# A change to a kernel

A Trainium2 kernel in raw Bass. Each change is traced through the code before it is run; then its result is given, and at the end why.

## The inputs

From the reference program:

~~~python
kernel_name = 'mk_gnn_resnorm_d2_gnn_r8_460da1'
~~~

The reference program's inputs, by name, type and shape:

~~~text
x: float32 [12500, 64]
src: int32 [400000]
dst: int32 [400000]
edge_attr_3: float32 [400000, 3]
L0_gnn_g: float32 [64, 192]
L0_gnn_mu: float32 [3, 3]
L0_gnn_sigma: float32 [3, 3]
L0_gnn_root_w: float32 [64, 64]
L0_gnn_bias: float32 [64]
L1_gnn_W_self1: float32 [64, 64]
L1_gnn_W_neigh1: float32 [64, 64]
L1_gnn_b1: float32 [64]
L1_gnn_W_self2: float32 [64, 64]
L1_gnn_W_neigh2: float32 [64, 64]
L1_gnn_b2: float32 [64]
~~~

## The kernel

This version passes the check below. Parts that the changes do not touch are left out, as marked.

~~~python
from contextlib import ExitStack
import concourse.bass as bass
from concourse import mybir
F32 = mybir.dt.float32
I32 = mybir.dt.int32
I16 = mybir.dt.int16
F16 = mybir.dt.float16
BF16 = mybir.dt.bfloat16
ALU = mybir.AluOpType
ACT = mybir.ActivationFunctionType
AX_X = mybir.AxisListType.X
P = 128
D = 64
K = 3
A = 3
TN = 125
LN_EPS = 1e-5
SIGMA_EPS = 1e-14
def gnn_kernel(nc, x, src, dst, attr, g, mu, sigma, root_w, bias, w_self1, w_neigh1, b1,
               w_self2, w_neigh2, b2, out):
    N = x.shape[0]
    E = src.shape[0]
    NT = N // TN
    NB = E // P
    CH = 125
    BC = NB // CH
    SB = 5
    NS = BC // SB
# ... lines 29 to 56 stand in the diff
        def sb(name, shape, dt=F32):
            return ctx.enter_context(nc.sbuf_tensor(name, shape, dt))
        def ps(name, shape):
            return ctx.enter_context(nc.psum_tensor(name, shape, F32))
        def sem(name):
            return ctx.enter_context(nc.semaphore(name))
        src_col = sb("src_col", [P, NB], I16)
        dst_col = sb("dst_col", [P, NB], I16)
        w_now = sb("w_now", [P, 2, K, BC])
        key_col = sb("key_col", [P, PB + PAD])
# ... lines 67 to 99 stand in the diff
        t_nat = [wide[0:CH, j * BC * P:(j + 1) * BC * P] for j in range(3)]
# ... lines 101 to 122 stand in the diff
        bias_t = sb("bias_t", [P, 3, D])
# ... lines 124 to 131 stand in the diff
        ptr = [[ps(f"ptr{s}{h}", [P, 512]) for h in range(2)] for s in range(2)]
        pout = [ps(f"pout{s}", [P, 512]) for s in range(2)]
        s_load = sem("s_load")
        s_src = sem("s_src")
        s_attr = sem("s_attr")
        s_const = sem("s_const")
        s_pre = sem("s_pre")
        s_sq = sem("s_sq")
        s_wexp = sem("s_wexp")
        s_nat = [sem(f"s_nat{f}") for f in range(7)]
        s_wdram = sem("s_wdram")
        s_first = sem("s_first")
# ... lines 144 to 158 stand in the diff
        s_wt = sem("s_wt")
        s_wp = sem("s_wp")
        s_tab = sem("s_tab")
        s_v = sem("s_v")
        s_table = sem("s_table")
        common = ("idx", "gath0", "gath1", "gfree", "local", "oh", "ohused", "added")
        sage = ("done", "a0", "a1", "afree0", "afree1", "dense", "split", "splitv")
        passes = [{k: sem(f"s{p}_{k}") for k in common + more} for p, more in enumerate((
            ("wg", "w0", "w1", "done"), sage, sage, (), ()))]
        common = ("catv", "tr", "eva", "mm", "z", "fin")
        epis = [{k: sem(f"e{p}_{k}") for k in common + more} for p, more in enumerate((
            ("x0", "x1", "evv", "keep", "finv", "fina"), ("cata",), ("cata", "finv", "fina")))]
        s_out = sem("s_out")
        s_tick = sem("s_tick")
        s_tickv = sem("s_tickv")
        block = ctx.enter_context(nc.Block())
        FIELDS = 7
        EV = [(k, min(4, BC - k)) for k in range(0, BC, 4)]
# ... lines 177 to 183 stand in the diff
                body(i * 2, 0, i)
                body(i * 2 + 1, 1, i)
                if after:
                    after()
            if n % 2:
                body(n - 1, 0, n // 2)
        def counter(eng, name):
            r = eng.alloc_register(name)
            eng.reg_mov(r, 0)
            return r
        def within(v, lo, hi, why):
            return nc.s_assert_within(v, lo, hi, skip_runtime_bounds_check_because=why)
        def number(eng, j, lo, hi):
            return eng.value_load(num_i[0:1, j:j + 1], min_val=lo, max_val=hi)
        T_N, Q2, Q3, BAD = range(4)
# ... lines 199 to 205 left out
        def epilogue_act(act, n):
            e = epis[n]
            last = 2 * D if n == 0 else 0
            def group(c, s, i):
# ... lines 210 to 226 left out
            if n != 1:
# ... lines 228 to 230 left out
                act.activation(stat[0:TN, 2, :], stat[0:TN, 1, :], ACT.Sqrt, bias=eps_t[0:TN, :],
                               scale=1.0 / D).then_inc(e["fina"], 1)
        def epilogue_dve(dve, n, link):
# ... lines 234 to 239 left out
            def group(c, s, i):
# ... lines 241 to 263 left out
            if n == 0:
                dve.wait_ge(e["keep"], NG + 2)
                nc.vector.tensor_tensor(a, a, b, ALU.add).then_inc(e["finv"], 1)
                dve.wait_ge(e["fina"], 1)
                link(nc.vector.tensor_tensor(a, b, c, ALU.add))
            else:
                link(nc.vector.tensor_tensor(a, a, b, ALU.add))
                dve.sem_inc(e["finv"], 1)
            link(nc.vector.tensor_reduce(stat[0:TN, 0, :], a, AX_X, ALU.add))
            link(nc.vector.tensor_scalar(stat[0:TN, 0, :], stat[0:TN, 0, :], 1.0 / D, None, ALU.mult))
            nc.vector.tensor_tensor(a, a, stat[0:TN, 0, :, None].broadcast_to([TN, NT, D]), ALU.subtract).then_inc(e["finv"], 1)
            dve.wait_ge(e["fina"], 2 if n == 0 else 1)
            dve.wait_ge(e["finv"], 2)
            nc.vector.tensor_reduce(stat[0:TN, 1, :], b, AX_X, ALU.add).then_inc(e["finv"], 1)
            dve.wait_ge(e["fina"], 3 if n == 0 else 2)
# ... lines 279 to 285 stand in the diff
                with sp.Fori(0, n, 1) as t:
                    for h in range(2):
                        sp.wait_ge(m[f"afree{h}"], t + 1)
# ... lines 289 to 291 left out
        def split_act(act, n):
# ... lines 293 to 296 left out
            act.sem_inc(m["split"], 1)
            for k in range(K):
                if k:
                    act.wait_ge(m["splitv"], k)
                act.copy(split[0:TN, :, k, :], feat if k == 0 else rest).then_inc(m["split"], 1)
        def split_dve(n, link):
# ... lines 303 to 309 left out
            e.wait_ge(m["split"], K + 1)
        @block.sync
        def _(sp):
            nat = lambda a: a.rearrange("(q e) -> q e", q=CH)
            sp.dma_start(dst_nat.bitcast(I32), nat(dst)).then_inc(s_load, 16)
            sp.dma_start(attr_nat.rearrange("p e a -> p (e a)"),
                         attr.rearrange("(q e) a -> q (e a)", q=CH)).then_inc(s_attr, 16)
            sp.dma_start(src_nat.bitcast(I32), nat(src)).then_inc(s_src, 16)
# ... lines 318 to 322 left out
                sp.dma_start(t[0:D, :], a).then_inc(s_wt, 16)
                sp.dma_start(t[D:P, :], b).then_inc(s_wt, 16)
            sp.wait_ge(s_evv, (len(evs) + 1) // 2)
# ... lines 326 to 335 stand in the diff
                sp.dma_start(w_now[:, s], w_dram[:, :, bass.ds(c * BC, BC)]).then_inc(passes[0][f"w{s}"], 16)
            pairs(sp, CH, load_w)
            xg = x.rearrange("(t p) d -> p t d", p=TN)
            e = epis[0]
            def load_x(c, s, i):
                sp.wait_ge(e["tr"], c + 1)
                sp.wait_ge(e["keep"], c + 1)
                sp.dma_start(cat[0:TN, s, :, 3 * D:4 * D],
                             xg[:, bass.ds(c * GT, GT), :]).then_inc(e[f"x{s}"], 16)
            pairs(sp, NG, load_x)
            sp.wait_ge(epis[0]["fin"], 1)
            sp.dma_start(table1.rearrange("(t p) d -> p t d", p=TN), acc[0:TN, :, 0:D]).then_inc(s_table, 16)
            load_counts(sp, passes[1])
            sp.wait_ge(epis[1]["fin"], 1)
            sp.dma_start(table2.rearrange("(t p) d -> p t d", p=TN), acc[0:TN, :, 2 * D:3 * D]).then_inc(s_table, 16)
            load_counts(sp, passes[2])
            sp.wait_ge(epis[2]["fin"], 1)
            sp.dma_start(out.rearrange("(t p) d -> p t d", p=TN), acc[0:TN, :, 0:D]).then_inc(s_out, 16)
            sp.wait_ge(s_out, 16)
        @block.gpsimd
        def _(pool):
            nc.gpsimd.iota(iota[:], pattern=[[1, P]], base=0, channel_multiplier=0,
                           allow_small_or_imprecise_dtypes=True).then_inc(s_const, 1)
            nc.gpsimd.iota(pidx[:], pattern=[[1, 1]], base=0, channel_multiplier=1,
                           allow_small_or_imprecise_dtypes=True).then_inc(s_const, 1)
            nc.gpsimd.iota(tile_base[:], pattern=[[TN, NT]], base=0, channel_multiplier=0,
# ... lines 362 to 368 stand in the diff
                    pool.wait_ge(m["gfree"], c + 1)
                    pool.sem_inc(s_tick, 1)
                    nc.gpsimd.tensor_copy(idx[:, s, :], src_col[:, bass.ds((c + first) * BC, BC)]).then_inc(m["idx"], 1)
                    pool.wait_ge(m["idx"], c + 1)
                    pool.sem_inc(s_tick, 1)
# ... lines 374 to 386 left out
        def _(act):
# ... lines 388 to 393 left out
            for j in range(K * A):
                if j:
                    act.wait_ge(s_sq, 2 * j)
                act.activation(sq_nat, attr_nat[:, :, j % A], ACT.Square,
                               bias=consts[0:CH, 0, j:j + 1]).then_inc(s_sq, 1)
            act.wait_ge(s_sq, 2 * K * A)
            for k in range(K):
                act.activation(w_nat[:, k, :], w_nat[:, k, :], ACT.Exp).then_inc(s_nat[4 + k], 1)
            for n, (f, k, m) in enumerate(evs):
                if n % 2:
                    evacuate(act, n, f, k, m, s_eva)
# ... lines 405 to 431 stand in the diff
                    split_act(act, n)
        @block.tensor
        def _(pe):
# ... lines 435 to 441 stand in the diff
            for n, (f, k, m) in enumerate(evs):
                if k == 0:
                    pe.wait_ge(s_nat[f], 1)
                if n >= 4:
                    pe.wait_ge(s_eva if n % 2 else s_evv, (n - 4) // 2 + 1)
                for j in range(m):
                    nq = nats[f].shape[0]
                    t = pe.transpose(banks[n % 4][:, j * nq:(j + 1) * nq],
                                     nats[f][:, (k + j) * P:(k + j + 1) * P], ident[0:nq, 0:nq])
# ... lines 451 to 465 stand in the diff
                def chunk(c, s, i):
                    many = pe.value_load(win_tab[0:1, 1, bass.ds(c + first, 1)], min_val=1, max_val=NT)
                    with pe.Fori(0, many, 1):
                        w = within(pe.snap(windows), 0, NT * CH, "windows so far")
                        if n:
                            pe.wait_ge(m[f"gath{s}"], 16 * BC * (i + 1))
                        pe.wait_ge(m["added"], within(pe.snap(adds), 0, NT * CH, "sums so far") + 1)
                        for t in range(NS):
                            if n == 0:
                                pe.wait_ge(m["wg"], c * NS + t + 1)
                            pe.wait_ge(m["oh"], w * NS + t + 1)
                            for b in range(SB):
                                moving = wgath[:, t * SB + b, :] if n == 0 else gath[:, s, t * SB + b, :]
                                mm = pe.matmul(sums[0:TN, 0:width], onehot[:, t, b, 0:TN], moving,
                                               start=(t == 0 and b == 0), stop=(t == NS - 1 and b == SB - 1))
# ... lines 481 to 507 stand in the diff
                    q3 = number(pe, Q3, 1, NT // LP + 2)
                    tiles = number(pe, T_N, 0, MOST)
                    with pe.Fori(0, q3, 1):
                        t = within(pe.snap(tile_no), 0, NT, "tiles so far")
                        with pe.If(t < tiles):
                            pe.wait_ge(m["split"], 4)
                            pe.wait_ge(m["added"], within(pe.snap(adds), 0, NT * CH, "sums so far") + 1)
                            for h in range(2):
                                pe.wait_ge(m[f"a{h}"], t * 16 + 16)
                                for q in range(HALF * h, HALF * h + HALF):
                                    mm = pe.matmul(cells[:, 0:K * D], tile_a[0:TN, q, :], split[0:TN, q, :, :],
                                                   start=(q == 0), stop=(q == SQ - 1))
                                mm.then_inc(m[f"afree{h}"], 1)
                            pe.reg_add(adds, adds, 1)
# ... lines 522 to 537 stand in the diff
                def group(c, s, i):
                    if n:
# ... lines 540 to 559 left out
        def _(dve):
            chain = [0]
            def link(ins):
                chain[0] += 1
                ins.then_inc(s_v, 1)
                dve.wait_ge(s_v, chain[0])
# ... lines 566 to 568 left out
            link(nc.vector.tensor_scalar(consts[:, 0, :], musig[:, 0, :], -1.0, None, ALU.mult))
            link(nc.vector.tensor_tensor(consts[:, 1, :], musig[:, 1, :], musig[:, 1, :], ALU.mult))
            dve.wait_ge(s_const, 3)
# ... lines 572 to 579 stand in the diff
            nc.vector.tensor_copy(src_nat, src_nat.bitcast(I32)).then_inc(s_nat[0], 1)
            d0, d1, d2 = (t[0:PC] for t in t_nat)
            whole = d1.bitcast(I16)[:, 0:BC * P]
# ... lines 583 to 596 left out
            for f in (2, 3):
                dve.sem_inc(s_nat[f], 1)
            for j in range(K * A):
                k, a = divmod(j, A)
                dve.wait_ge(s_sq, 2 * j + 1)
                if a == 0:
                    nc.vector.tensor_scalar(w_nat[:, k, :], sq_nat, consts[0:CH, 3, j:j + 1], None,
                                            ALU.mult).then_inc(s_sq, 1)
                else:
                    nc.vector.scalar_tensor_tensor(w_nat[:, k, :], sq_nat, consts[0:CH, 3, j:j + 1],
                                                   w_nat[:, k, :], ALU.mult, ALU.add).then_inc(s_sq, 1)
# ... lines 608 to 618 stand in the diff
                link(nc.vector.tensor_scalar(unused, first_dst, group_first[0:TN, j:j + 1], None, ALU.is_lt,
# ... lines 620 to 629 stand in the diff
            link(nc.vector.tensor_scalar(sq_t[0:CH], span[0:CH], 1.0 / TN, None, ALU.mult))
            link(nc.vector.tensor_copy(spi[0:CH], sq_t[0:CH]))
            link(nc.vector.tensor_copy(sq_t[0:CH], spi[0:CH]))
# ... lines 633 to 640 left out
            nc.vector.tensor_scalar(win[0:CH, 1:2], win[0:CH, 1:2], 1.0, None, ALU.add).then_inc(s_wp, 1)
            for n, (f, k, m) in enumerate(evs):
                if n % 2 == 0:
# ... lines 644 to 713 stand in the diff
                dve.sem_inc(m["gfree"], 2)
                dve.sem_inc(m["added"], 1)
                def chunk(c, s, i):
                    tile0 = dve.value_load(win_tab[0:1, 0, bass.ds(c + first, 1)], min_val=0, max_val=NT - 1)
                    many = dve.value_load(win_tab[0:1, 1, bass.ds(c + first, 1)], min_val=1, max_val=NT)
                    if n == 0:
                        dve.wait_ge(m[f"w{s}"], 16 * (i + 1))
                        dve.wait_ge(m[f"gath{s}"], 16 * BC * (i + 1))
                        for t in range(NS):
                            sl = slice(t * SB, (t + 1) * SB)
                            w = w_now[:, s, :, sl].rearrange("p k b -> p b k")
                            nc.vector.tensor_tensor(
                                wgath[:, sl, 0:K * D].rearrange("p b (k d) -> p b k d", k=K),
                                gath[:, s, sl, :][:, :, None, :].broadcast_to([P, SB, K, D]),
                                w[:, :, :, None].broadcast_to([P, SB, K, D]), ALU.mult).then_inc(m["wg"], 1)
                        dve.wait_ge(m["wg"], c * NS + NS)
                        dve.sem_inc(m["gfree"], 1)
                    with dve.Fori(0, many, 1) as w:
                        k = within(dve.snap(windows), 0, NT * CH, "windows so far")
                        tile = within(tile0 + w, 0, NT - 1, "tile0 + many <= NT")
                        nc.vector.tensor_scalar(local[:], dst_col[:, bass.ds((c + first) * BC, BC)],
                                                tile_base[:, bass.ds(tile, 1)], None,
                                                ALU.subtract).then_inc(m["local"], 1)
                        dve.wait_ge(m["local"], k + 1)
                        for t in range(NS):
                            nc.vector.tensor_tensor(
                                onehot[:, t, :, 0:TN],
                                iota[:, None, 0:TN].broadcast_to([P, SB, TN]),
                                local[:, t * SB:(t + 1) * SB, None].broadcast_to([P, SB, TN]),
                                ALU.is_equal).then_inc(m["oh"], 1)
                        dve.wait_ge(m["ohused"], k * NS + NS)
                        dve.wait_ge(m["added"], within(dve.snap(adds), 0, NT * CH, "sums so far") + 1)
                        a = acc[0:TN, bass.ds(tile, 1), lo:lo + width].rearrange("p t d -> p (t d)")
                        nc.vector.tensor_tensor(a, sums[0:TN, 0:width], a, ALU.add).then_inc(m["added"], 1)
                        dve.reg_add(windows, windows, 1)
                        dve.reg_add(adds, adds, 1)
# ... lines 750 to 756 stand in the diff
                m = passes[n]
                def dense_adds():
                    q3 = number(dve, Q3, 1, NT // LP + 2)
                    tiles = number(dve, T_N, 0, MOST)
                    with dve.Fori(0, q3, 1):
                        t = within(dve.snap(tile_no), 0, NT, "tiles so far")
                        with dve.If(t < tiles):
                            tile = within(t, 0, NT - 1, "below tiles")
                            dve.wait_ge(m["afree1"], t + 2)
                            dve.wait_ge(m["added"], within(dve.snap(adds), 0, NT * CH, "sums so far") + 1)
                            nc.vector.tensor_reduce(dense_sum[0:TN, :],
                                                    cells[0:TN, 0:K * D].rearrange("p (k d) -> p d k", k=K),
                                                    AX_X, ALU.add).then_inc(m["dense"], 1)
                            dve.wait_ge(m["dense"], t + 1)
                            a = acc[0:TN, bass.ds(tile, 1), D:2 * D].rearrange("p t d -> p (t d)")
                            nc.vector.tensor_tensor(a, a, dense_sum[0:TN, :], ALU.add).then_inc(m["added"], 1)
# ... lines 773 to 778 left out
                else:
                    split_dve(n, link)
                    link(nc.vector.memset(acc[0:TN, :, D:2 * D], 0.0))
                    for h in range(2):
                        dve.sem_inc(m[f"afree{h}"], 1)
# ... lines 784 to 802 stand in the diff
def kernel(**inputs):
    import numpy as np
# ... lines 805 to 817 left out
~~~

## The check

Each version is built for the chip and then run in the instruction-level simulator with its race detector on. The run must end, and the outputs must be finite and agree with the reference within bounds. A version can fail by a data race, a semaphore race, a deadlock, NaN or inf, wrong values, a read of memory that it has not written, or a refusal by the build. The simulator fills memory that was never written with NaN and refuses most reads of bytes that still belong to an earlier tile.

## Change 1, to the kernel above

~~~diff
--- before.py
+++ after.py
@@ -29,28 +29,30 @@
     GT = 4
     NG = NT // GT
     assert NT * TN == N and NB * P == E and CH * BC == NB and NS * SB == BC and NG * GT == NT
-    PC = 50
+    PC = 61
     PB = PC * BC
     PAD = 3
     GN = 5
     TG = TN // GN
-    PAIRS = CH // 2
     GP = 21
     NGT = TN * GP
     SQ = N // TN
     CW = SQ * GN
     KEY = 512
-    EXACT = 2048
-    SAFE = EXACT // (2 * P)
+    GB = 3
+    GI = 5
+    SLOTS = 3
     HALF = SQ // 2
-    MOST = 60
-    STORED = MOST + -(-2 * PAIRS // TG)
+    MOST = 58
+    STORED = MOST + -(-CH * GI // TG)
     LP = (CH - PC) // 2
-    assert CW <= KEY and NGT >= PAIRS * (TG * NT // PAIRS + 2) and (LP + 1) * 2 > CH - PC
+    Q2_MAX = -(-MOST * TG // (GI * CH))
+    assert CW <= KEY and NGT >= CH * GI * Q2_MAX and (LP + 1) * 2 > CH - PC and TG % GI == 0
+    assert GI * GB % SLOTS == 0
     AW = K * D + 1
     table1 = nc.dram_tensor("table_x1", [N, D], F32).ap()
     w_dram = nc.dram_tensor("edge_weights", [P, K, NB], F32).ap()
-    group_dram = nc.dram_tensor("group_table", [2, NGT], I32).ap()
+    group_dram = nc.dram_tensor("group_table", [NGT], I32).ap()
     counts = nc.dram_tensor("counts", [STORED, TN, SQ, P], F16).ap()
     table2 = nc.dram_tensor("table_h", [N, D], F32).ap()
     with ExitStack() as ctx:
@@ -67,33 +69,41 @@
         sp_col = sb("sp_col", [P, PB + PAD])
         acc = sb("acc", [P, NT, AW])
         gath = sb("gath", [P, 2, BC, D])
-        wide = sb("wide", [P, SQ * K * D // 2])
+        TILE = SQ * P // 2
+        wide = sb("wide", [P, BC * AW + 2 * TILE + 1])
+        stored = wide[:, BC * AW + 1:BC * AW + 1 + 2 * TILE].bitcast(F16) \
+            .rearrange("p (j s d) -> p j s d", j=2, s=SQ)
+        tile_a = stored[:, 1]
         wgath = wide[:, 0:BC * AW].rearrange("p (b a) -> p b a", b=BC)
         w_col = wide[:, 0:K * NB].rearrange("p (k b) -> p k b", k=K)
-        split = wide[:].bitcast(BF16).rearrange("p (s k d) -> p s k d", s=SQ, k=K)
-        tile_a = sb("tile_a", [P, SQ, P], F16)
-        cell_oh = sb("cell_oh", [P, 2, KEY], F16)
-        sp_oh = sb("sp_oh", [P, 2, P], F16)
-        iota_h = sb("iota_h", [P, KEY], F16)
-        zero_h = sb("zero_h", [P, P], F16)
-        key_base = sb("key_base", [P, 1])
+        split = wide[:, 0:SQ * K * D // 2].bitcast(BF16).rearrange("p (s k d) -> p s k d", s=SQ, k=K)
+        cell_oh = sb("cell_oh", [P, SLOTS, CW], F16)
+        small = cell_oh[:].rearrange("p n c -> p (n c)")[:, 0:2 * (5 * NT + D)].bitcast(F32)
+        stat = small[:, 0:4 * NT].rearrange("p (j t) -> p j t", j=4)
+        rcount = small[:, 4 * NT:5 * NT]
+        dense_sum = small[:, 5 * NT:5 * NT + D]
+        sp_oh = sb("sp_oh", [P, GI, GB, TN], F16)
+        iota_h = sb("iota_h", [P, CW], F16)
+        key_base = sb("key_base", [P, GI])
+        key_rel = sb("key_rel", [P, GI, GB])
+        one_col = sb("one_col", [P, 1])
         group_first = sb("group_first", [P, GP + 1])
         below = sb("below", [P, GP + 1])
-        gtab = sb("gtab", [P, 3, GP])
-        gtab_i = sb("gtab_i", [P, 2, GP], I32)
-        cell_max = sb("cell_max", [P, 2])
-        bad_col = sb("bad_col", [P, 1])
-        row = sb("row", [1, 3, P])
+        gtab = sb("gtab", [P, GP])
+        gtab_i = sb("gtab_i", [P, GP], I32)
+        bad_col = sb("bad_col", [P, 2])
         num = sb("num", [1, 8])
         num_i = sb("num_i", [1, 8], I32)
-        dense_sum = sb("dense_sum", [P, D])
         onehot = sb("onehot", [P, NS, SB, P])
+        flat_oh = onehot[:].rearrange("p n b c -> p (n b c)")
+        row = flat_oh[0:1, 0:4 * P].rearrange("o (j c) -> o j c", j=4)
+        steps = flat_oh[0:1, 4 * P:5 * P]
         idx = sb("idx", [P, 2, BC], I32)
         local = sb("local", [P, BC])
         acc_flat = acc[:].rearrange("p t a -> p (t a)")
         attr_nat = acc_flat[0:CH, 0:A * BC * P].rearrange("p (e a) -> p e a", a=A)
         w_nat = acc_flat[0:CH, A * BC * P:2 * A * BC * P].rearrange("p (k e) -> p k e", k=K)
-        ab = tile_a[:].rearrange("p s d -> p (s d)").bitcast(F32)
+        ab = wide[:, BC * AW + 1 + TILE:BC * AW + 1 + 2 * TILE]
         dst_nat = ab[0:CH, 0:BC * P]
         src_nat = ab[0:CH, BC * P:2 * BC * P]
         sq_nat = onehot[:].rearrange("p n b c -> p (n b c)")[0:CH, 0:BC * P]
@@ -101,22 +111,20 @@
         gflat = gath[:].rearrange("p s b d -> p (s b d)")
         first_dst = gflat[0:TN, 0:PB]
         unused = gflat[0:TN, BC * P // 2:BC * P // 2 + PB]
-        group_tab = acc[TN:TN + 1].rearrange("o t a -> o (t a)")[:, 0:2 * NGT].bitcast(I32) \
-            .rearrange("o (j g) -> o j g", j=2)
+        group_tab = acc[TN:TN + 1].rearrange("o t a -> o (t a)")[:, 0:NGT].bitcast(I32)
         assert 2 * A * BC * P <= NT * AW and PB <= BC * P // 2
         musig = sb("musig", [P, 2, K * A])
         consts = sb("consts", [P, 4, K * A])
         iota = sb("iota", [P, P])
         pidx = sb("pidx", [P, 1])
         ident = sb("ident", [P, P])
-        later = sb("later", [P, P])
         tile_base = sb("tile_base", [P, NT])
         span = sb("span", [P, 2])
         spi = sb("spi", [P, 2], I32)
         sq_t = sb("sq_t", [P, 2])
         fix = sb("fix", [P, 2])
         win = sb("win", [P, 2])
-        win_tab = sb("win_tab", [1, 3, P], I32)
+        win_tab = sb("win_tab", [1, 2, P], I32)
         cat = wide[:, 0:2 * GT * 2 * P].rearrange("p (s t c) -> p s t c", s=2, t=GT)
         catT = onehot[:].rearrange("p n b c -> p (n b c)")[:, 0:4 * GT * TN] \
             .rearrange("p (s h t q) -> p s h t q", s=2, h=2, t=GT)
@@ -124,8 +132,6 @@
         w0 = sb("w0", [P, 2, D])
         w1 = sb("w1", [P, D])
         w2 = sb("w2", [P, D])
-        rcount = sb("rcount", [P, NT])
-        stat = sb("stat", [P, 4, NT])
         eps_t = sb("eps_t", [P, 1])
         sums = ps("sums", [P, 512])
         cells = ps("cells", [P, 512])
@@ -144,15 +150,15 @@
         s_gdram = sem("s_gdram")
         s_gtab = sem("s_gtab")
         s_base = sem("s_base")
-        s_cready = sem("s_cready")
+        s_rel = sem("s_rel")
+        s_cell = sem("s_cell")
+        s_abs = sem("s_abs")
+        s_sp = sem("s_sp")
+        s_stored = sem("s_stored")
         s_cused = sem("s_cused")
-        s_cells = sem("s_cells")
         s_evac = sem("s_evac")
         s_aout = sem("s_aout")
-        s_cmax = sem("s_cmax")
         s_start = sem("s_start")
-        s_flag = sem("s_flag")
-        s_high = sem("s_high")
         s_tr = sem("s_tr")
         s_evv = sem("s_evv")
         s_eva = sem("s_eva")
@@ -177,7 +183,9 @@
         evs = [(f, k, m) for f in range(FIELDS) for k, m in EV]
         nats = [src_nat, dst_nat, t_nat[2][0:PC], t_nat[0][0:PC]] + [w_nat[:, k, :] for k in range(K)]
         cols = [src_col[:], dst_col[:], key_col[:, 0:PB], sp_col[:, 0:PB]] + [w_col[:, k, :] for k in range(K)]
-        firsts = [pout[0], pout[1], cells]
+        firsts = [pout[0], pout[1], cells, sums]
+        FB = 512 // PC
+        group_cells = [cells, pout[0], pout[1], ptr[0][0], ptr[0][1]]
         banks = [ptr[0][0], ptr[0][1], ptr[1][0], ptr[1][1]]
         def pairs(eng, n, body, after=None):
             with eng.Fori(0, n // 2, 1) as i:
@@ -279,7 +287,7 @@
             link(nc.vector.reciprocal(stat[0:TN, 3, :], stat[0:TN, 2, :]))
             nc.vector.tensor_tensor(a, a, stat[0:TN, 3, :, None].broadcast_to([TN, NT, D]), ALU.mult).then_inc(e["fin"], 1)
         def load_counts(sp, m):
-            sp.wait_ge(s_flag, 2)
+            sp.wait_ge(s_tab, 1)
             with sp.If(number(sp, BAD, 0, 1) < 1):
                 sp.wait_ge(m["split"], 1)
                 n = number(sp, T_N, 1, MOST)
@@ -326,10 +334,9 @@
             sp.wait_ge(s_eva, len(evs) // 2)
             sp.dma_start(w_dram, w_col).then_inc(s_wdram, 16)
             sp.wait_ge(s_gtab, 1)
-            for j in range(2):
-                sp.dma_start(group_dram[j].rearrange("(q g) -> q g", q=TN), gtab_i[0:TN, j, :]).then_inc(s_gdram, 16)
-            sp.wait_ge(s_gdram, 32)
-            sp.dma_start(group_tab, group_dram.rearrange("(o j) g -> o j g", o=1)).then_inc(s_gdram, 16)
+            sp.dma_start(group_dram.rearrange("(q g) -> q g", q=TN), gtab_i[0:TN, :]).then_inc(s_gdram, 16)
+            sp.wait_ge(s_gdram, 16)
+            sp.dma_start(group_tab, group_dram.rearrange("(o g) -> o g", o=1)).then_inc(s_gdram, 16)
             sp.wait_ge(s_wdram, 16)
             def load_w(c, s, i):
                 sp.wait_ge(passes[0]["gfree"], c + 1)
@@ -362,7 +369,7 @@
                            allow_small_or_imprecise_dtypes=True).then_inc(s_const, 1)
             nc.gpsimd.iota(group_first[0:TN, :], pattern=[[GN, GP + 1]], base=0, channel_multiplier=GN * GP,
                            allow_small_or_imprecise_dtypes=True).then_inc(s_const, 1)
-            nc.gpsimd.iota(iota_h[:], pattern=[[1, KEY]], base=0, channel_multiplier=0,
+            nc.gpsimd.iota(iota_h[:], pattern=[[1, CW]], base=0, channel_multiplier=0,
                            allow_small_or_imprecise_dtypes=True).then_inc(s_const, 1)
             def gather_chunks(m, n, first, many):
                 def gather(c, s, i):
@@ -405,27 +412,52 @@
             act.wait_ge(s_evv, (len(evs) + 1) // 2)
             act.wait_ge(s_eva, len(evs) // 2)
             act.wait_ge(s_start, 1)
-            column, tile_no, group_no = (counter(act, x) for x in ("column", "tile_no", "group_no"))
+            act.wait_ge(s_gdram, 32)
+            column, tile_no, half, group_no = (
+                counter(act, x) for x in ("column", "tile_no", "half", "group_no"))
+            first_block = [act.alloc_register(f"act_first{u}") for u in range(GI)]
             def store_groups():
-                q2 = number(act, Q2, 1, NGT // PAIRS)
+                q2 = number(act, Q2, 1, Q2_MAX)
                 with act.Fori(0, q2, 1):
-                    g = within(act.snap(group_no), 0, NGT, "as many groups as PAIRS * q2")
-                    j = within(act.snap(column), 0, TN - GN, "cleared at the end of a tile")
-                    act.wait_ge(s_cells, g + 1)
-                    act.copy(tile_a[0:TN, :, bass.ds(j, GN)],
-                             cells[0:TN, 0:CW].rearrange("p (s j) -> p s j", j=GN)).then_inc(s_evac, 1)
-                    act.reg_add(group_no, group_no, 1)
-                    act.reg_add(column, column, GN)
-                    with act.If(j >= TN - GN):
+                    g = within(act.snap(group_no), 0, NGT - GI, "GI * CH * q2 groups")
+                    j = within(act.snap(column), 0, TN - GI * GN, "cleared at the end of a tile")
+                    s = within(act.snap(half), 0, 1, "0 and 1 in turn")
+                    act.reg_load(first_block, group_tab[0:1, bass.ds(g, GI)])
+                    def source_one_hots(u):
+                        b = within(act.snap(first_block[u]), 0, PB - 1, "a block")
+                        act.wait_ge(s_cused, (g + u) * GB + GB)
+                        for i in range(GB):
+                            act.activation(sp_oh[:, u, i, :], iota_h[:, 0:TN], ACT.Abs,
+                                           bias=sp_col[:, bass.ds(b + i, 1)], scale=-1.0).then_inc(s_abs, 1)
+                        act.wait_ge(s_abs, (g + u) * GB + GB)
+                        act.activation(sp_oh[:, u], sp_oh[:, u], ACT.Relu, bias=one_col[:],
+                                       scale=-1.0).then_inc(s_sp, 1)
+                    def evacuate_cells(u):
+                        act.wait_ge(s_cused, (g + u) * GB + GB + GI * GB)
+                        act.copy(stored[0:TN, bass.ds(s, 1), :, bass.ds(j + u * GN, GN)]
+                                 .rearrange("p o s j -> p (o s) j"),
+                                 group_cells[u][0:TN, 0:CW].rearrange("p (s j) -> p s j", j=GN)).then_inc(s_evac, 1)
+                    source_one_hots(0)
+                    act.wait_ge(s_aout, within(act.snap(tile_no), 0, STORED - 1, "tiles begun") * 16 + 16)
+                    for u in range(1, GI):
+                        source_one_hots(u)
+                        evacuate_cells(u - 1)
+                    evacuate_cells(GI - 1)
+                    act.reg_add(group_no, group_no, GI)
+                    act.reg_add(column, column, GI * GN)
+                    with act.If(j >= TN - GI * GN):
                         t = within(act.snap(tile_no), 0, STORED - 1, "as many tiles as groups / TG")
-                        act.wait_ge(s_evac, g + 2)
+                        act.wait_ge(s_evac, g + 2 * GI)
                         act.dma_start(counts[bass.ds(t, 1)].rearrange("o p s d -> (o p) s d"),
-                                      tile_a[0:TN]).then_inc(s_aout, 16)
-                        act.wait_ge(s_aout, t * 16 + 16)
+                                      stored[0:TN, bass.ds(s, 1)].rearrange("p o s d -> p (o s) d")).then_inc(s_aout, 16)
                         act.reg_mov(column, 0)
                         act.reg_add(tile_no, tile_no, 1)
-            with act.Fori(0, PAIRS, 1):
+                        act.reg_mov(half, 1 - s)
+            with act.Fori(0, CH, 1):
                 store_groups()
+            act.wait_ge(s_evac, within(act.snap(group_no), 0, NGT, "groups so far") + GI)
+            act.wait_ge(s_aout, within(act.snap(tile_no), 0, STORED, "tiles so far") * 16 + 32)
+            act.sem_inc(s_stored, 1)
             for n in range(3):
                 epilogue_act(act, n)
                 if n < 2:
@@ -435,7 +467,7 @@
             pe.wait_ge(s_v, 4)
             pe.wait_ge(s_nat[1], 1)
             for k in range(BC):
-                t = pe.matmul(firsts[k // 10][0:TN, k % 10 * PC:(k % 10 + 1) * PC],
+                t = pe.matmul(firsts[k // FB][0:TN, k % FB * PC:(k % FB + 1) * PC],
                               dst_nat[0:PC, k * P:k * P + 1].broadcast_to([PC, TN]), ident[0:PC, 0:PC],
                               start=True, stop=True)
             t.then_inc(s_first, 1)
@@ -451,15 +483,16 @@
                 t.then_inc(s_tr, 1)
             pe.wait_ge(s_wp, 1)
             for o, c, r in ((sums[0:1, 0:P], win[0:CH, 0:1], ident), (sums[0:1, P:2 * P], win[0:CH, 1:2], ident),
-                            (sums[0:1, 2 * P:3 * P], win[0:CH, 1:2], later), (sums[0:1, 3 * P:4 * P], sq_t[0:CH, 1:2], ident),
+                            (sums[0:1, 2 * P:3 * P], sq_t[0:CH, 1:2], ident),
                             (cells[0:1, 0:P], span[0:CH, 0:1], ident), (cells[0:1, P:2 * P], span[0:CH, 1:2], ident),
-                            (cells[0:1, 2 * P:3 * P], bad_col[0:CH, :], ident)):
+                            (cells[0:1, 2 * P:3 * P], bad_col[0:CH, 0:1], ident),
+                            (cells[0:1, 3 * P:4 * P], bad_col[0:CH, 1:2], ident)):
                 t = pe.matmul(o[:, 0:CH], c, r[0:CH, 0:CH], start=True, stop=True)
             t.then_inc(s_wp, 1)
             pe.wait_ge(s_tab, 1)
-            windows, adds, pair_no, group_no, tile_no = (
-                counter(pe, x) for x in ("pe_windows", "pe_adds", "pe_pairs", "pe_groups", "pe_tiles"))
-            def sum_chunks(m, n, first, number_of, after=None):
+            windows, adds, group_no, tile_no = (
+                counter(pe, x) for x in ("pe_windows", "pe_adds", "pe_groups", "pe_tiles"))
+            def sum_chunks(m, n, first, number_of, after_chunk=None, after_pair=None):
                 width = AW if n == 0 else D
                 pe.reg_mov(windows, 0)
                 pe.reg_mov(adds, 0)
@@ -481,27 +514,24 @@
                             mm.then_inc(m["ohused"], 1)
                         pe.reg_add(windows, windows, 1)
                         pe.reg_add(adds, adds, 1)
-                pairs(pe, number_of, chunk, after)
-            pe.wait_ge(s_gdram, 48)
+                    if after_chunk:
+                        after_chunk()
+                pairs(pe, number_of, chunk, after_pair)
+            pe.wait_ge(s_gdram, 32)
             pe.wait_ge(s_start, 1)
             def count_groups():
-                q2 = number(pe, Q2, 1, NGT // PAIRS)
+                q2 = number(pe, Q2, 1, Q2_MAX)
                 with pe.Fori(0, q2, 1):
-                    g = within(pe.snap(group_no), 0, NGT - 1, "as many groups as PAIRS * q2")
-                    n2 = pe.value_load(group_tab[0:1, 1, bass.ds(g, 1)], min_val=1, max_val=PB)
-                    pe.wait_ge(s_evac, g + 1)
-                    pe.wait_ge(s_cready, within(pe.snap(pair_no), 0, PB + NGT, "pairs so far") * 4 + 2)
-                    pe.matmul(cells[0:TN, 0:CW], zero_h[:, 0:TN], iota_h[:, 0:CW], start=True, stop=False)
-                    with pe.Fori(0, n2, 1):
-                        k = within(pe.snap(pair_no), 0, PB + NGT, "pairs so far")
-                        for u in range(2):
-                            pe.wait_ge(s_cready, k * 4 + 2 * u + 2)
-                            pe.matmul(cells[0:TN, 0:CW], sp_oh[:, u, 0:TN], cell_oh[:, u, 0:CW],
-                                      start=False, stop=False).then_inc(s_cused, 1)
-                        pe.reg_add(pair_no, pair_no, 1)
-                    pe.matmul(cells[0:TN, 0:CW], zero_h[:, 0:TN], iota_h[:, 0:CW],
-                              start=False, stop=True).then_inc(s_cells, 1)
-                    pe.reg_add(group_no, group_no, 1)
+                    g = within(pe.snap(group_no), 0, NGT - GI, "GI * CH * q2 groups")
+                    for u in range(GI):
+                        pe.wait_ge(s_evac, g + u + 1)
+                        pe.wait_ge(s_sp, g + u + 1)
+                        for i in range(GB):
+                            n = u * GB + i
+                            pe.wait_ge(s_cell, g * GB + n + 2)
+                            pe.matmul(group_cells[u][0:TN, 0:CW], sp_oh[:, u, i, :], cell_oh[:, n % SLOTS, :],
+                                      start=(i == 0), stop=(i == GB - 1)).then_inc(s_cused, 1)
+                    pe.reg_add(group_no, group_no, GI)
             for n in range(3):
                 m = passes[n]
                 def dense_tiles():
@@ -522,16 +552,12 @@
                             pe.reg_add(tile_no, tile_no, 1)
                 if n == 0:
                     sum_chunks(m, n, 0, CH, count_groups)
-                    pe.wait_ge(m["done"], 1)
-                    pe.wait_ge(s_evac, within(pe.snap(group_no), 0, NGT, "groups so far") + 1)
-                    pe.matmul(cells[0:1, 0:TN], cell_max[0:TN, 0:1], ident[0:TN, 0:TN],
-                              start=True, stop=True).then_inc(s_high, 1)
+                    pe.wait_ge(s_stored, 1)
                 else:
-                    pe.wait_ge(s_flag, 2)
                     with pe.If(number(pe, BAD, 0, 1) > 0):
                         sum_chunks(passes[2 + n], n, 0, PC)
                     pe.reg_mov(tile_no, 0)
-                    sum_chunks(m, n, PC, CH - PC, dense_tiles)
+                    sum_chunks(m, n, PC, CH - PC, None, dense_tiles)
                 e = epis[n]
                 pe.wait_ge(s_wt, 16 * 11)
                 weights = [[w0[:, 0, :], w0[:, 1, :]], [w1[:]], [w2[:]]][n]
@@ -572,8 +598,7 @@
             nc.vector.tensor_scalar(consts[:, 2, :], consts[:, 1, :], SIGMA_EPS, -2.0, ALU.add, ALU.mult)
             nc.vector.memset(eps_t[:], LN_EPS)
             link(nc.vector.tensor_scalar(ident[:], iota[:], pidx[:, 0:1], None, ALU.is_equal))
-            nc.vector.reciprocal(consts[:, 3, :], consts[:, 2, :])
-            link(nc.vector.tensor_scalar(later[:], iota[:], pidx[:, 0:1], None, ALU.is_gt))
+            link(nc.vector.reciprocal(consts[:, 3, :], consts[:, 2, :]))
             dve.wait_ge(s_load, 16)
             nc.vector.tensor_copy(dst_nat, dst_nat.bitcast(I32)).then_inc(s_nat[1], 1)
             dve.wait_ge(s_src, 16)
@@ -608,11 +633,11 @@
             dve.wait_ge(s_sq, 2 * K * A)
             fall = sq_nat[:, 0:BC * P - 1]
             link(nc.vector.tensor_tensor(fall, dst_nat[:, 0:BC * P - 1], dst_nat[:, 1:BC * P], ALU.is_gt))
-            link(nc.vector.tensor_reduce(bad_col[0:CH], fall, AX_X, ALU.max))
+            link(nc.vector.tensor_reduce(bad_col[0:CH, 0:1], fall, AX_X, ALU.max))
             dve.wait_ge(s_first, 1)
-            for j in range(0, BC, 10):
-                c = min(10, BC - j) * PC
-                nc.vector.tensor_copy(first_dst[:, j * PC:j * PC + c], firsts[j // 10][0:TN, 0:c])
+            for j in range(0, BC, FB):
+                c = min(FB, BC - j) * PC
+                nc.vector.tensor_copy(first_dst[:, j * PC:j * PC + c], firsts[j // FB][0:TN, 0:c])
             dve.wait_ge(s_const, 5)
             link(nc.vector.memset(gtab[:], 0.0))
             for j in range(GP + 1):
@@ -620,10 +645,9 @@
                                              ALU.add, accum_out=below[0:TN, j:j + 1]))
             link(nc.vector.tensor_scalar(below[0:TN, :], below[0:TN, :], -1.0, 0.0, ALU.add, ALU.max))
             lo_b, hi_b = below[0:TN, 0:GP], below[0:TN, 1:GP + 1]
-            link(nc.vector.tensor_tensor(gtab[0:TN, 1, :], hi_b, lo_b, ALU.subtract))
-            link(nc.vector.tensor_scalar(gtab[0:TN, 1, :], gtab[0:TN, 1, :], 0.5, 1.1, ALU.mult, ALU.add))
-            link(nc.vector.tensor_copy(gtab_i[0:TN, 0, :], lo_b))
-            nc.vector.tensor_copy(gtab_i[0:TN, 1, :], gtab[0:TN, 1, :]).then_inc(s_gtab, 1)
+            link(nc.vector.tensor_tensor(gtab[0:TN, :], hi_b, lo_b, ALU.subtract))
+            link(nc.vector.tensor_reduce(bad_col[0:TN, 1:2], gtab[0:TN, :], AX_X, ALU.max))
+            nc.vector.tensor_copy(gtab_i[0:TN, :], lo_b).then_inc(s_gtab, 1)
             dve.wait_ge(s_nat[1], 1)
             nc.vector.tensor_reduce(span[0:CH, 0:1], dst_nat, AX_X, ALU.min)
             link(nc.vector.tensor_reduce(span[0:CH, 1:2], dst_nat, AX_X, ALU.max))
@@ -644,70 +668,72 @@
                     evacuate(dve, n, f, k, m, s_evv)
             dve.wait_ge(s_wp, 2)
             link(nc.vector.tensor_copy(win_tab[0:1, :, 0:CH],
-                                       sums[0:1, 0:3 * P].rearrange("o (j c) -> o j c", j=3)[:, :, 0:CH]))
+                                       sums[0:1, 0:2 * P].rearrange("o (j c) -> o j c", j=2)[:, :, 0:CH]))
             link(nc.vector.tensor_copy(row[0:1, :, 0:CH],
-                                       cells[0:1, 0:3 * P].rearrange("o (j c) -> o j c", j=3)[:, :, 0:CH]))
-            link(nc.vector.tensor_reduce(num[0:1, 4:5], sums[0:1, 3 * P:3 * P + PC], AX_X, ALU.max))
+                                       cells[0:1, 0:4 * P].rearrange("o (j c) -> o j c", j=4)[:, :, 0:CH]))
+            link(nc.vector.tensor_reduce(num[0:1, 4:5], sums[0:1, 2 * P:2 * P + PC], AX_X, ALU.max))
             link(nc.vector.tensor_scalar(num[0:1, 0:1], num[0:1, 4:5], 1.0, None, ALU.add))
             link(nc.vector.tensor_scalar(num[0:1, 7:8], num[0:1, 0:1], float(MOST), None, ALU.is_gt))
             link(nc.vector.tensor_scalar(num[0:1, 0:1], num[0:1, 0:1], float(MOST), None, ALU.min))
-            link(nc.vector.tensor_scalar(num[0:1, 1:2], num[0:1, 0:1], float(TG) / PAIRS, 1.3, ALU.mult, ALU.add))
-            link(nc.vector.tensor_scalar(num[0:1, 2:3], num[0:1, 0:1], 1.0 / LP, 1.3, ALU.mult, ALU.add))
+            for k, per in ((1, GI * CH / TG), (2, float(LP))):
+                link(nc.vector.tensor_scalar(steps[:], iota[0:1, :], per, None, ALU.mult))
+                link(nc.vector.tensor_scalar(steps[:], steps[:], num[0:1, 0:1], None, ALU.is_lt,
+                                             ALU.add, accum_out=num[0:1, k:k + 1]))
             link(nc.vector.tensor_tensor(row[0:1, 0, 0:CH - 1], row[0:1, 1, 0:CH - 1], row[0:1, 0, 1:CH], ALU.is_gt))
             link(nc.vector.tensor_reduce(num[0:1, 5:6], row[0:1, 0, 0:CH - 1], AX_X, ALU.max))
             link(nc.vector.tensor_reduce(num[0:1, 6:7], row[0:1, 2, 0:CH], AX_X, ALU.max))
             link(nc.vector.tensor_tensor(num[0:1, 3:4], num[0:1, 5:6], num[0:1, 6:7], ALU.max))
             link(nc.vector.tensor_tensor(num[0:1, 3:4], num[0:1, 3:4], num[0:1, 7:8], ALU.max))
-            link(nc.vector.tensor_copy(num_i[0:1, 0:3], num[0:1, 0:3]))
-            nc.vector.tensor_copy(num_i[0:1, 3:4], num[0:1, 3:4]).then_inc(s_tab, 1)
+            link(nc.vector.tensor_reduce(num[0:1, 5:6], row[0:1, 3, 0:TN], AX_X, ALU.max))
+            link(nc.vector.scalar_tensor_tensor(num[0:1, 3:4], num[0:1, 5:6], float(GB - 1), num[0:1, 3:4],
+                                                ALU.is_gt, ALU.max))
+            link(nc.vector.tensor_scalar(num[0:1, 6:7], num[0:1, 3:4], -1.0, 1.0, ALU.mult, ALU.add))
+            link(nc.vector.tensor_tensor(num[0:1, 0:1], num[0:1, 0:1], num[0:1, 6:7], ALU.mult))
+            nc.vector.tensor_copy(num_i[0:1, 0:4], num[0:1, 0:4]).then_inc(s_tab, 1)
             dve.wait_ge(s_tab, 1)
             dve.wait_ge(s_evv, (len(evs) + 1) // 2)
             dve.wait_ge(s_eva, len(evs) // 2)
+            dve.wait_ge(s_wdram, 16)
             nc.vector.memset(key_col[:, PB:PB + PAD], -1.0)
             nc.vector.memset(sp_col[:, PB:PB + PAD], 0.0)
-            nc.vector.memset(tile_a[:, :, TN:P], 0.0)
-            nc.vector.memset(zero_h[:], 0.0)
-            nc.vector.memset(key_base[:], 0.0)
-            link(nc.vector.memset(cell_max[:], 0.0))
+            nc.vector.memset(stored[:, 1, :, TN:P], 0.0)
+            nc.vector.memset(one_col[:], 1.0)
+            for u in range(GI):
+                nc.vector.memset(key_base[:, u:u + 1], float(u * KEY))
+            link(nc.vector.memset(stored[:, 0, :, TN:P], 0.0))
             dve.sem_inc(s_start, 1)
-            dve.sem_inc(s_evac, 1)
-            dve.sem_inc(s_cused, 2)
+            dve.sem_inc(s_evac, GI)
+            dve.sem_inc(s_cused, GI * GB)
+            dve.sem_inc(s_cell, 1)
             dve.sem_inc(s_base, 1)
-            dve.sem_inc(s_cmax, 1)
-            dve.wait_ge(s_gdram, 48)
+            dve.sem_inc(s_aout, 32)
+            dve.wait_ge(s_gdram, 32)
             dve.wait_ge(s_wdram, 16)
-            adds, windows, pair_no, group_no, tile_no, high_no = (
-                counter(dve, x) for x in ("adds", "windows", "pairs", "groups", "tiles", "high"))
+            adds, windows, group_no, bases, tile_no = (
+                counter(dve, x) for x in ("adds", "windows", "groups", "bases", "tiles"))
+            first_block = [dve.alloc_register(f"dve_first{u}") for u in range(GI)]
             def one_hots():
-                q2 = number(dve, Q2, 1, NGT // PAIRS)
-                with dve.Fori(0, q2, 1):
-                    g = within(dve.snap(group_no), 0, NGT - 1, "as many groups as PAIRS * q2")
-                    b0 = dve.value_load(group_tab[0:1, 0, bass.ds(g, 1)], min_val=0, max_val=PB - 1)
-                    n2 = dve.value_load(group_tab[0:1, 1, bass.ds(g, 1)], min_val=1, max_val=PB)
-                    with dve.Fori(0, n2, 1) as j:
-                        dve.wait_ge(s_base, g + 1)
-                        k = within(dve.snap(pair_no), 0, PB + NGT, "pairs so far")
-                        for u in range(2):
-                            b = within(b0 + j * 2 + u, 0, PB + PAD - 1, "the last block of a group, and two more")
-                            dve.wait_ge(s_cused, k * 2 + u + 1)
-                            nc.vector.tensor_scalar(sp_oh[:, u, 0:TN], iota_h[:, 0:TN], sp_col[:, bass.ds(b, 1)],
-                                                    None, ALU.is_equal).then_inc(s_cready, 1)
-                            nc.vector.tensor_scalar(cell_oh[:, u, 0:CW], iota_h[:, 0:CW], key_base[:],
-                                                    key_col[:, bass.ds(b, 1)], ALU.add, ALU.is_equal).then_inc(s_cready, 1)
-                        dve.reg_add(pair_no, pair_no, 1)
-                    with dve.If(n2 > SAFE):
-                        h = within(dve.snap(high_no), 0, NGT, "at most one to a group") * 2
-                        dve.wait_ge(s_evac, g + 2)
-                        dve.wait_ge(s_cmax, h + 1)
-                        nc.vector.tensor_reduce(cell_max[0:TN, 1:2], cells[0:TN, 0:CW], AX_X, ALU.max).then_inc(s_cmax, 1)
-                        dve.wait_ge(s_cmax, h + 2)
-                        nc.vector.tensor_tensor(cell_max[0:TN, 0:1], cell_max[0:TN, 0:1], cell_max[0:TN, 1:2],
-                                                ALU.max).then_inc(s_cmax, 1)
-                        dve.reg_add(high_no, high_no, 1)
-                    dve.wait_ge(s_cready, within(dve.snap(pair_no), 0, PB + NGT, "pairs so far") * 4)
-                    nc.vector.tensor_scalar(key_base[:], key_base[:], float(KEY), None, ALU.add).then_inc(s_base, 1)
-                    dve.reg_add(group_no, group_no, 1)
-            def add_chunks(m, n, first, number_of, after=None):
+                q2 = number(dve, Q2, 1, Q2_MAX)
+                with dve.Fori(0, q2, 1) as it:
+                    g = within(dve.snap(group_no), 0, NGT - GI, "GI * CH * q2 groups")
+                    dve.reg_load(first_block, group_tab[0:1, bass.ds(g, GI)])
+                    dve.wait_ge(s_cell, g * GB + 1)
+                    dve.wait_ge(s_base, within(dve.snap(bases), 0, NGT // GI, "times so far") + 1)
+                    for u in range(GI):
+                        b = within(dve.snap(first_block[u]), 0, PB - 1, "a block")
+                        nc.vector.tensor_scalar(key_rel[:, u, :], key_col[:, bass.ds(b, GB)], key_base[:, u:u + 1],
+                                                None, ALU.subtract).then_inc(s_rel, 1)
+                    dve.wait_ge(s_rel, g + GI)
+                    nc.vector.tensor_scalar(key_base[:], key_base[:], float(GI * KEY), None, ALU.add).then_inc(s_base, 1)
+                    for u in range(GI):
+                        for i in range(GB):
+                            n = u * GB + i
+                            dve.wait_ge(s_cused, g * GB + n + GI * GB - SLOTS + 1)
+                            nc.vector.tensor_scalar(cell_oh[:, n % SLOTS, :], iota_h[:], key_rel[:, u, i:i + 1],
+                                                    None, ALU.is_equal).then_inc(s_cell, 1)
+                    dve.reg_add(group_no, group_no, GI)
+                    dve.reg_add(bases, bases, 1)
+            def add_chunks(m, n, first, number_of, after_chunk=None, after_pair=None):
                 lo, width = (0, AW) if n == 0 else (D, D)
                 dve.reg_mov(windows, 0)
                 dve.reg_mov(adds, 0)
@@ -750,7 +776,9 @@
                     if n:
                         dve.wait_ge(m["ohused"], within(dve.snap(windows), 0, NT * CH, "windows so far") * NS)
                         dve.sem_inc(m["gfree"], 1)
-                pairs(dve, number_of, chunk, after)
+                    if after_chunk:
+                        after_chunk()
+                pairs(dve, number_of, chunk, after_pair)
                 dve.wait_ge(m["added"], within(dve.snap(adds), 0, NT * CH, "sums so far") + 1)
                 dve.sem_inc(s_tickv, 1)
             for n in range(3):
@@ -784,19 +812,10 @@
                     with dve.If(number(dve, BAD, 0, 1) > 0):
                         add_chunks(passes[2 + n], n, 0, PC)
                     dve.reg_mov(tile_no, 0)
-                    add_chunks(m, n, PC, CH - PC, dense_adds)
+                    add_chunks(m, n, PC, CH - PC, None, dense_adds)
                 dve.sem_inc(m["done"], 1)
                 if n == 0:
-                    dve.wait_ge(s_high, 1)
-                    link(nc.vector.tensor_reduce(num[0:1, 5:6], cells[0:1, 0:TN], AX_X, ALU.max))
-                    link(nc.vector.scalar_tensor_tensor(num[0:1, 3:4], num[0:1, 5:6], float(EXACT), num[0:1, 3:4],
-                                                        ALU.is_gt, ALU.max))
-                    link(nc.vector.tensor_scalar(num[0:1, 6:7], num[0:1, 3:4], -1.0, 1.0, ALU.mult, ALU.add))
-                    link(nc.vector.tensor_tensor(num[0:1, 0:1], num[0:1, 0:1], num[0:1, 6:7], ALU.mult))
-                    nc.vector.tensor_copy(num_i[0:1, 0:1], num[0:1, 0:1]).then_inc(s_flag, 1)
-                    dve.wait_ge(s_flag, 1)
-                    link(nc.vector.tensor_copy(num_i[0:1, 3:4], num[0:1, 3:4]))
-                    dve.sem_inc(s_flag, 1)
+                    dve.wait_ge(s_stored, 1)
                 epilogue_dve(dve, n, link)
 _INS = ["x", "src", "dst", "edge_attr_3", "L0_gnn_g", "L0_gnn_mu", "L0_gnn_sigma", "L0_gnn_root_w", "L0_gnn_bias",
         "L1_gnn_W_self1", "L1_gnn_W_neigh1", "L1_gnn_b1", "L1_gnn_W_self2", "L1_gnn_W_neigh2", "L1_gnn_b2"]
~~~

### Trace

1. Hunks in order.
   - Constants: PC 50→61; groups of GB=3 blocks, GI=5 at a time, SLOTS=3, MOST=58; `group_dram` becomes one row.
   - Buffers: `wide` grows and holds two `stored` halves, with `tile_a` the second; `stat`, `rcount`, `dense_sum` alias `cell_oh`; `row`, `steps` alias `onehot`; `ab` moves into `wide`; `later` and `zero_h` go.
   - Semaphores: `s_rel`, `s_cell`, `s_abs`, `s_sp`, `s_stored` are new; `s_cready`, `s_cells`, `s_cmax`, `s_flag`, `s_high` go.
   - PSUM: `firsts` gets `sums`; `group_cells` names five banks.
   - SP: one group table DMA out and one back; counts load waits `s_tab`.
   - ACT: builds `sp_oh`, evacuates five banks, stores tiles from alternating halves.
   - PE: `FB` split, new row matmuls, fixed three matmuls per group.
   - DVE: new limits, `steps` counts, `key_rel`, `cell_oh` ring, start-up increments, `s_stored` wait.

2. Sizes. The old three `firsts` banks at ten blocks each give BC=25 (a multiple of 5 above 20, with 30 excluded below). `2*A*BC*P <= NT*AW` gives 19200 <= 193*NT, `CW <= 512` gives NT<=102, and GT=4 gives NT=100. BC=30 would need NT at least 120. So PB=1525, CW=500, TILE=6400, Q2_MAX=ceil(1450/625)=3, STORED=83, NGT=2625>=1875. All asserts hold; LP=32 and 66>64.

3. Does SBUF still hold it? Bytes per partition: src/dst columns 12500, `w_now` 600, key and sp columns 12224, `acc` 77200, `gath` 12800, `wide` 17626*4=70504, `cell_oh` 3000, `sp_oh` 3750, `iota_h` 1000, small group buffers and numbers 500, `onehot` 12800, `idx`/`local` 300, `musig`/`consts` 216, `iota`/`pidx`/`ident`/`tile_base` 1428, five pairs 40, `win_tab` 1024, weights 1024, `eps_t` 4, `bias_t` 768. The total is 211682. The SBUF page's 208 KiB is 212992. Rounding each tensor to 32 bytes adds about 540, giving about 212224. It fits narrowly.

4. Do the aliases collide? `stored` is wide[4826:17626], half 0 is 4826..11225, half 1 is 11226..17625. `ab` is exactly half 1 and `t_nat` ends at 9600. `w_col` ends at 9375, inside half 0; DVE now does `dve.wait_ge(s_wdram, 16)` before the half 0 memset and `s_start`, and ACT waits `s_start`. `wgath` ends at 4825. `small` needs 1128 of 1500 F16 elements.

5. `firsts`: FB=8, so k=24 uses bank index 3, `sums`, columns 0..60. DVE copies 8, 8, 8 and 1 blocks, ending at 1525. The later use of `sums` waits `s_wp`, which DVE raises after those copies. `row` takes flat 0..511 of `onehot` and `steps` 512..639; `fall` was reduced and linked earlier. The four `cells` quarters written match the four read.

6. Counts: 49 tiles are expected if destinations are spread evenly, about 6100 nodes. `steps` multiples of 25 below 49: two, so 1250 groups, 50 tiles >= 49. At the cap 58: three, 75 tiles < 83. For Q3, multiples of 32 below 49: two, giving 64 slots.

7. DVE ring. Start values: `s_cused`=15, `s_cell`=1, `s_base`=1. For cell c=3g+n the wait is c+13; the slot's previous user is c-3, whose matmul brings the semaphore to 15+c-2=c+13. Exact. `key_rel` is rewritten only after `s_cell >= 3g+1`; `key_base` is updated after `s_rel >= g+5`. Block reads end at PB-1+2, inside PAD. The largest base used is 1874*512=959488, exact in fp32.

8. PE: at g=0 the first wait is `s_evac >= 1` (5 present), `s_sp >= 1`, `s_cell >= 2`. A bank is reused at g+u once evacuation g+u-5 has landed: 5+(g+u-4)=g+u+1. `start=(i == 0)` clears its bank, and five banks are separate from `sums`. No second open group shares one.

9. ACT: `sp_oh[u]` reuse waits 3(g+u)+3, the count after the old group's three matmuls. `s_abs` orders Abs before Relu. 1-|iota-sp| clipped at zero is a correct one-hot on integers. Evacuation waits 3(g+u)+18, exact. For the tile store, `s_evac >= g+10` covers all five evacuations.

10. Is a half free before it is refilled? Quoted: `act.wait_ge(s_aout, ... "tiles begun") * 16 + 16)`, DVE start `dve.sem_inc(s_aout, 32)`, and `.then_inc(s_aout, 16)` on each tile DMA. The old wait right after the DMA is removed.
    - Tile 0: wait 16, present 32. Tile 1: wait 32, present.
    - Tile 2 (half 0 again): wait 48. DMA 0 read half 0 and DMA 1 half 1; both have been issued.
    - When DMA 1 was issued, nothing had required DMA 0 to end: tile 1 waited only for 32, which DVE supplied.

11. So both DMAs may be in flight on one semaphore. The value 48 needs sixteen increments, and some can be DMA 1's. The Trainium skill's DMA page says each transfer's engines post their +1 independently, completion is not FIFO per issuing engine, and two in-flight DMAs sharing one semaphore let such a wait pass early. A middle tile t=20 waits 336, with DMA 18 and DMA 19 both possibly outstanding. The last tile has the same form.

12. Does something else order DMA 0 before DMA 1's issue? Between them stand five `store_groups` trips, with waits on `s_cused`, `s_abs`, `s_evac`, none raised by a DMA. No wait closes it. The other buffered loads use one semaphore per slot (`gath0`/`gath1`, `w0`/`w1`, `a0`/`a1`, `x0`/`x1`); this store does not. The overwritten bytes would be half 0 under DMA 0, a data race that rests on the same ambiguous wait.

13. Remaining places. The end wait `tile_no*16 + 32` needs all DMAs, so it is sound. `s_stored` then guards `stat` over `cell_oh`, and `split` and the `tile_a` reload over `wide`. PE and DVE both run groups after each chunk, and ACT runs CH trips, so counts agree and no cycle shows. `BAD` and T_N are final at `s_tab`, so dropping `s_flag` is consistent.

14. Weighing: rings, banks, aliases and space close. What stays open is `s_aout`, where increments of two stores in flight can satisfy the wait for the older. The forecast is a semaphore race at the third tile, unless the checker treats same-queue stores as completing in order or their timing leaves only one in flight.

Verdict before the run: it fails with a semaphore race (chance of passing: 33 in 100).

### Result

The version failed with a semaphore race.

~~~text
SemaphoreRace: Activation (I-6451) waits for semaphore $126 s_aout >= 48, which can be met by Activation (I-1789) (incremented it to 48) and also by Activation (I-1789) (incremented it to 64): on hardware the wait may pass after either.
~~~

## Trying a fix

Steps 10 to 12 already found this fault. The Activation wait `s_aout >= 48` opens tile 2 and means store 0. I-1789 is the tile store in its loop: store 0 raises 32 to 48 and store 1 to 64, unordered. Each store must wait for its predecessor.

~~~diff
--- before.py
+++ after.py
@@ -449,4 +449,5 @@
                         t = within(act.snap(tile_no), 0, STORED - 1, "as many tiles as groups / TG")
                         act.wait_ge(s_evac, g + 2 * GI)
+                        act.wait_ge(s_aout, t * 16 + 32)
                         act.dma_start(counts[bass.ds(t, 1)].rearrange("o p s d -> (o p) s d"),
                                       stored[0:TN, bass.ds(s, 1)].rearrange("p o s d -> p (o s) d")).then_inc(s_aout, 16)
~~~

Store t now starts only at 32 + 16t, when store t-1 has landed, so one store is in flight. The refill wait for tile t+1 asks the same count, and store t's increments come after those it counts. Store t can still run while the other half fills. The first store needs 32, which DVE supplies, so no cycle appears. Space is unchanged. The risk is a second fault in the long later passes. Chance of passing: 80 in 100.

The patched version passed the check.

The run confirms that the wait before each store removes the race and that no other fault shows in the check; the patched version was not run on a chip. The patch cures the fault. It gives up the overlap of two stores, while a store can still run as the other half fills. From tile 1 on the kept refill wait is redundant, since the wait before the preceding store asked for the same count. No other printed place shows the slip.

## Why change 1 failed

The rule is that two transfers in flight on one semaphore make a partial count ambiguous; it comes from the message and from the Trainium skill's DMA page. The earlier kernel had one staging buffer and waited right after each store, so no two stores were ever in flight.

A chip could be harmed (not run). By the page's rule, an outer dimension of 125 gives k = 5, so the ACT sequencer adds 11 at once per store: 32+11+11 = 54 passes the third tile's wait before any data lands. The copies can then overwrite half 0 while its first store still reads it.

The trace in hindsight. The forecast was right. Steps 10 to 12 decided it, and they hold. Recounted, 336 at t=20 equals 32+16*19, so store 18 is the one meant. The 540 bytes of rounding in step 3 rest on an assumed padding rule, though the unrounded 211682 recounts. The result settles the doubt in step 14: the checker does not treat stores from one issuing engine as completing in order. The overwrite of half 0 named in step 12 has the same cause, and the patched version does not have it.

To carry over. When a single staging buffer becomes two halves and the wait after each store is relaxed, write down which stores can be in flight when the shared semaphore's wait is reached; where a preset lets two be outstanding, a wait that means only the older store needs a semaphore per half or a wait before the next store; a wait that counts every store issued, as the one at the end does, is sound as it stands.
